# A change to a kernel

A Trainium2 kernel in raw Bass. Each change is traced through the code before it is run; then its result is given, and at the end why.

## The inputs

From the reference program:

~~~python
kernel_name = 'mk_dlrm_tower_d1_rec_r8_3235a7'
~~~

The reference program's inputs, by name, type and shape:

~~~text
r_dense_x: float32 [2048, 128]
ids: int32 [2048, 26]
tbl_0: float32 [1250, 128]
tbl_1: float32 [125000, 128]
tbl_2: float32 [1000, 128]
tbl_3: float32 [1000, 128]
tbl_4: float32 [1250, 128]
tbl_5: float32 [12500, 128]
tbl_6: float32 [12500, 128]
tbl_7: float32 [1000, 128]
tbl_8: float32 [12500, 128]
tbl_9: float32 [1000, 128]
tbl_10: float32 [1000, 128]
tbl_11: float32 [1000, 128]
tbl_12: float32 [1250, 128]
tbl_13: float32 [1250, 128]
tbl_14: float32 [12500, 128]
tbl_15: float32 [1250, 128]
tbl_16: float32 [12500, 128]
tbl_17: float32 [1250, 128]
tbl_18: float32 [1000, 128]
tbl_19: float32 [1250, 128]
tbl_20: float32 [1250, 128]
tbl_21: float32 [1000, 128]
tbl_22: float32 [1000, 128]
tbl_23: float32 [12500, 128]
tbl_24: float32 [1250, 128]
tbl_25: float32 [1000, 128]
W_top1: float32 [479, 512]
b_top1: float32 [512]
W_top2: float32 [512, 256]
b_top2: float32 [256]
W_top3: float32 [256, 1]
~~~

## The kernel

This version passes the check below.

~~~python
from contextlib import ExitStack
from itertools import product
import numpy as np
import concourse.bass as bass
from concourse import mybir
F32 = mybir.dt.float32
F32R = mybir.dt.float32r
I32 = mybir.dt.int32
ALU = mybir.AluOpType
ACT = mybir.ActivationFunctionType
P = 128
FIELDS = 26
VECS = FIELDS + 1
SLOT = 32
PER_MM = P // SLOT
QS = P // PER_MM
TILES_PER_CHUNK = 2
FGROUP = 4
LOOKED_UP = [2, 3, 7, 9, 10, 18]
GROUPS = [[0, 4, 8, 12], [1, 6, 11, 16], [13, 14, 15], [5, 17], [19, 20, 21], [22, 23, 24, 25]]
GATHERED = [f for group in GROUPS for f in group]
assert sorted(GATHERED + LOOKED_UP) == list(range(FIELDS))
BANK = 512
PAIRS = FIELDS * VECS // 2
RUNS = [[6, 7, 8, 9, 10, 12, 14, 16, 18, 20, 22, 24, 26], [1, 2, 3, 4, 5, 11, 13, 15, 17, 19, 21, 23, 25]]
RUN_PAIRS = [sum(run) for run in RUNS]
assert sorted(RUNS[0] + RUNS[1]) == list(range(1, VECS)) and all(P < n < 2 * P for n in RUN_PAIRS)
LEFT = RUN_PAIRS[1] - P
RUN_AT = [0, RUN_PAIRS[0] + max(LEFT, SLOT)]
INTER = RUN_AT[1] + RUN_PAIRS[1] - RUNS[1][-1] + SLOT
SAMPLE_STEPS = [(run[k], RUN_AT[n] + sum(run[:k])) for k in range(len(RUNS[0])) for n, run in enumerate(RUNS)]
ENDS = [1 + max(step for step, (f, at) in enumerate(SAMPLE_STEPS) if f in run and at < start + P)
        for run, start in zip(RUNS, RUN_AT)]
PAIR_STEPS = [(0, P, ENDS[0]), (RUN_AT[1], P, ENDS[1]), (P, PAIRS - 2 * P, FIELDS + 1)]
COPIED = FIELDS + 1
GRAM_M = P - SLOT + FIELDS
GRAM_Q = 8
def dlrm_tower(nc, x_cols, ids, lookup_ids, tables, w1, b1, w2, b2, w3, y):
    D, B = x_cols.shape
    T = B // P
    CHUNKS = T // TILES_PER_CHUNK
    H1, H2 = w1.shape[1], w2.shape[1]
    M1, M2 = H1 // P, H2 // P
    NCOL = TILES_PER_CHUNK * P
    SQ = TILES_PER_CHUNK * QS
    PAIR_CHUNKS = [(c, min(P, PAIRS - c)) for c in range(0, PAIRS, P)]
    assert len(PAIR_CHUNKS) == len(PAIR_STEPS)
    K1 = len(PAIR_CHUNKS) + 1
    ROWS = tables[LOOKED_UP[0]].shape[0]
    KT = -(-ROWS // P)
    KP = ROWS // KT
    assert all(tables[f].shape[0] == ROWS == KT * KP for f in LOOKED_UP)
    NL = len(LOOKED_UP)
    ONEHOTS = NL // 2
    assert NL == 2 * ONEHOTS
    x_v = x_cols.rearrange("d (t p) -> d t p", t=T)
    ids_v = ids.rearrange("(p t) f -> p t f", t=T)
    y_v = y.rearrange("(p t) o -> p (t o)", t=T)
    with ExitStack() as ctx:
        def sb(name, shape, dt=F32):
            return ctx.enter_context(nc.sbuf_tensor(name, shape, dt))
        def ps(name, shape):
            return ctx.enter_context(nc.psum_tensor(name, shape, F32))
        def sem(name):
            return ctx.enter_context(nc.semaphore(name))
        idx = [sb(f"idx{s}", [P, FIELDS], I32) for s in range(2)]
        rows = [sb(f"rows{s}", [P, len(GATHERED), D]) for s in range(2)]
        place = {f: n for n, f in enumerate(GATHERED)}
        vecs = sb("vecs", [P, TILES_PER_CHUNK, QS, PER_MM, SLOT])
        staged = [sb(f"staged{b}", [P, KT * D]) for b in range(2)]
        table_hi = sb("table_hi", [KP, NL, KT, D], F32R)
        table_lo = sb("table_lo", [KP, NL, KT, D], F32R)
        row_no_i = sb("row_no_i", [KP, KT], I32)
        row_no = sb("row_no", [KP, KT])
        ids_bc = [sb(f"ids_bc{h}", [KP, ONEHOTS, NCOL], I32) for h in range(2)]
        onehot = sb("onehot", [KP, ONEHOTS, KT, NCOL], F32R)
        gram = sb("gram", [P, FIELDS, TILES_PER_CHUNK, QS])
        inter = sb("inter", [P, TILES_PER_CHUNK, INTER])
        pairs_hi = sb("pairs_hi", [P, len(PAIR_CHUNKS), NCOL], F32R)
        pairs_lo = sb("pairs_lo", [P, len(PAIR_CHUNKS), NCOL], F32R)
        dense_next = sb("dense_next", [P, NCOL])
        dense_hi = sb("dense_hi", [P, NCOL], F32R)
        dense_lo = sb("dense_lo", [P, NCOL], F32R)
        hid1 = [sb(f"hid1_{b}", [P, NCOL]) for b in range(2)]
        hid1_hi = sb("hid1_hi", [P, M1, NCOL], F32R)
        hid1_lo = sb("hid1_lo", [P, M1, NCOL], F32R)
        hid2 = sb("hid2", [P, M2, NCOL])
        w1_hi = sb("w1_hi", [P, K1, H1], F32R)
        w1_lo = sb("w1_lo", [P, K1, H1], F32R)
        w2_hi = sb("w2_hi", [P, M1, H2], F32R)
        w2_lo = sb("w2_lo", [P, M1, H2], F32R)
        w3_sb = sb("w3_sb", [P, M2])
        b1_sb = sb("b1_sb", [P, M1])
        b2_sb = sb("b2_sb", [P, M2])
        y_sb = sb("y_sb", [P, T])
        ident = sb("ident", [P, P])
        tr_ps = [ps(f"tr_ps{b}", [P, FGROUP, P]) for b in range(2)]
        gram_ps = [ps(f"gram_ps{b}", [P, 2, BANK]) for b in range(2)]
        tower_ps = [ps(f"tower_ps{b}", [P, BANK]) for b in range(2)]
        weights_loaded = sem("weights_loaded")
        staged_loaded = [sem(f"staged_loaded{b}") for b in range(2)]
        staged_hi = sem("staged_hi")
        staged_split = sem("staged_split")
        hi_ready = sem("hi_ready")
        hid1_split = sem("hid1_split")
        row_no_done = sem("row_no_done")
        row_no_ready = sem("row_no_ready")
        ids_bc_loaded = [sem(f"ids_bc_loaded{h}") for h in range(2)]
        onehot_ready = [sem(f"onehot_ready{n}") for n in range(ONEHOTS)]
        idx_loaded = [sem(f"idx_loaded{s}") for s in range(2)]
        rows_loaded = [[sem(f"rows_loaded{s}_{g}") for g in range(len(GROUPS))] for s in range(2)]
        dense_loaded = sem("dense_loaded")
        ident_zeroed = sem("ident_zeroed")
        ident_ready = sem("ident_ready")
        pads_ready = sem("pads_ready")
        samples_up = [sem(f"samples_up{s}") for s in range(TILES_PER_CHUNK)]
        dense_ready = sem("dense_ready")
        tr_ready = sem("tr_ready")
        tr_evac = sem("tr_evac")
        gram_ready = sem("gram_ready")
        gram_evac = [sem(f"gram_evac{b}") for b in range(2)]
        tower_ready = sem("tower_ready")
        tower_evac = [sem(f"tower_evac{b}") for b in range(2)]
        y_stored = sem("y_stored")
        pool_gate = sem("pool_gate")
        pe_gate = sem("pe_gate")
        NG = len(GROUPS)
        TRS = NL + TILES_PER_CHUNK * NG
        GR = QS // GRAM_Q
        GRS = TILES_PER_CHUNK * GR
        SPLITS = 1 + len(PAIR_CHUNKS)
        def between(a, b):
            out, used = [], 0
            for n, step in enumerate(a):
                out.append(step)
                until = len(b) * (n + 1) // len(a)
                out += b[used:until]
                used = until
            return out + b[used:]
        N_P = len(PAIR_CHUNKS)
        S0, S1, S2, S3, H0 = 18, 6, 12, 26, 20
        def of(chunk, stage, *counts):
            return [(chunk, stage, *at) for at in product(*counts)]
        rows_of = lambda s: of(0, "rows", [s], range(NG))
        grams_of = lambda s: of(0, "gram", [s], range(GR))
        samples_of = lambda s: of(0, "samples", [s], range(COPIED))
        onehots_of = lambda h: of(1, "onehots", [h], range(ONEHOTS), range(KT))
        before = lambda steps: [(chunk - 1, *step) for chunk, *step in steps]
        lookups = of(1, "lookup", range(NL))
        pairs, layer1s = of(-1, "pairs", range(N_P)), of(-1, "layer1", range(M1))
        layer2s, layer3s = of(-1, "layer2", range(M2)), of(-1, "layer3", range(TILES_PER_CHUNK))
        dense_vector = of(0, "dense vector")
        START = (dense_vector
                 + between(between(before(lookups[ONEHOTS:]), rows_of(0)[:3]) + between(rows_of(0)[3:], pairs[:2]),
                           before(samples_of(1)[S2:]))
                 + between(between(grams_of(0), pairs[2:] + layer1s[:3]), onehots_of(0)[:H0]))
        ROUND = (START
                 + between(layer1s[3:] + between(rows_of(1)[:-1], layer2s), onehots_of(0)[H0:] + samples_of(0)[:S0])
                 + rows_of(1)[-1:] + layer3s + of(0, "dense")
                 + between(grams_of(1), samples_of(0)[S0:])
                 + samples_of(1)[:S1]
                 + between(lookups[:ONEHOTS], between(onehots_of(1), samples_of(1)[S1:S2])))
        own = lambda steps: [(chunk + 1, *step) for chunk, *step in steps]
        LAST = (START
                + between(layer1s[3:] + between(rows_of(1)[:-1], layer2s), samples_of(0)[:S0])
                + rows_of(1)[-1:] + layer3s + of(0, "dense")
                + between(grams_of(1), samples_of(0)[S0:])
                + of(0, "layer1 step", [N_P], range(M1))
                + samples_of(1)[:S3] + own(pairs[:1]) + samples_of(1)[S3:] + own(pairs[1:2])
                + of(0, "layer1 step", [0], range(2)) + own(pairs[2:]) + of(0, "layer1 step", [0], range(2, M1))
                + of(0, "layer1 step", range(1, N_P), range(M1)) + of(0, "layer1 sum", range(M1))
                + of(0, "layer2 step", range(M1), range(M2)) + of(0, "layer2 sum", range(M2)) + own(layer3s))
        FILL = []
        for n in range(ONEHOTS):
            FILL += of(1, "onehots", [0], [n], range(KT)) + of(1, "split", [n])
        for n in range(ONEHOTS):
            FILL += of(1, "lookup", [n]) + of(1, "onehots", [1], [n], range(KT)) + of(1, "split", [ONEHOTS + n])
        TR_USE = {tuple(at): n for n, at in enumerate(
            [at for ahead in (1, 0) for chunk, *at in ROUND if chunk == ahead and at[0] in ("lookup", "rows")])}
        assert len(TR_USE) == TRS and all(TR_USE["lookup", n] < TR_USE["rows", 0, NG - 1] for n in range(NL))
        AT_P = 0
        AT_1 = AT_P + N_P
        AT_2 = AT_1 + M1
        AT_3 = AT_2 + M2
        USES = AT_3 + 1
        assert USES % 2 == 0 and TRS % 2 == 0 and GRS % 2 == 0
        def chunks_of_w1(c, n):
            return [(w1_hi[0:n, c, :], w1_lo[0:n, c, :], w1[c * P:c * P + n, :])]
        pair_rows = [chunks_of_w1(c, size)[0] for c, (at, size) in enumerate(PAIR_CHUNKS)]
        dense_rows = (w1_hi[:, K1 - 1, :], w1_lo[:, K1 - 1, :], w1[PAIRS:PAIRS + D, :])
        LOADS = [[(table_hi[:, n].rearrange("p k d -> p (k d)"), table_lo[:, n].rearrange("p k d -> p (k d)"),
                   tables[f].rearrange("(p k) d -> p (k d)", k=KT))] for n, f in enumerate(LOOKED_UP)]
        w1_parts = pair_rows + [dense_rows]
        LOADS += [w1_parts[c:c + 2] for c in range(0, K1, 2)]
        LOADS += [[(w2_hi[:, c, :], w2_lo[:, c, :], w2[c * P:(c + 1) * P, :]) for c in range(M1)]]
        def staged_at(load):
            at = 0
            for hi, lo, src in LOADS[load]:
                rows_, cols = src.shape
                yield staged[load % 2][0:rows_, at:at + cols], hi, lo, src
                at += cols
        def staged_count(load):
            return 16 * sum(len(LOADS[n]) for n in range(load % 2, load + 1, 2))
        def gathered(g, chunks):
            return 16 * len([f for f in GROUPS[g] if f < FIELDS]) * chunks
        def transposed(s, chunks):
            return TRS * (chunks - 1) + TR_USE["rows", s, NG - 1] + 1
        def drain_bank(m):
            return gram_ps[m // 2][:, m % 2]
        def lookup_out(n):
            return tr_ps[TR_USE["lookup", n] % 2][:, 0:TILES_PER_CHUNK, :]
        block = ctx.enter_context(nc.Block())
        @block.sync
        def _(sp):
            def load_ids_bc(h, chunk):
                sp.dma_start(ids_bc[h][:], lookup_ids[h * ONEHOTS:(h + 1) * ONEHOTS, bass.ds(chunk * NCOL, NCOL)]
                             .unsqueeze(0).to_broadcast([KP, ONEHOTS, NCOL])).then_inc(ids_bc_loaded[h], 16)
            def load_next_ids_bc(h, chunk):
                sp.wait_ge(onehot_ready[ONEHOTS - 1], 2 * chunk - 1 + h)
                load_ids_bc(h, chunk)
            def load_idx(s, i):
                t = bass.ds(i * TILES_PER_CHUNK + s, 1)
                sp.dma_start(idx[s][:], ids_v[:, t, :].rearrange("p a f -> p (a f)")).then_inc(idx_loaded[s], 16)
            def load_dense(i):
                tiles = bass.ds(i * TILES_PER_CHUNK, TILES_PER_CHUNK)
                sp.dma_start(dense_next[:].rearrange("d (t p) -> d t p", t=TILES_PER_CHUNK),
                             x_v[:, tiles, :]).then_inc(dense_loaded, 16)
            def load_tiles(i):
                for s in range(TILES_PER_CHUNK):
                    sp.wait_ge(tr_ready, transposed(s, i))
                    load_idx(s, i)
                sp.wait_ge(dense_ready, i + 1)
                load_dense(i)
            load_idx(0, 0)
            load_ids_bc(0, 0)
            for n in range(len(LOADS)):
                if n >= 2:
                    sp.wait_ge(staged_split, n - 1)
                for dst, _, _, src in staged_at(n):
                    sp.dma_start(dst, src).then_inc(staged_loaded[n % 2], 16)
                if n == 1:
                    load_idx(1, 0)
                    load_dense(0)
                    load_ids_bc(1, 0)
                if n == NL:
                    load_next_ids_bc(0, 1)
            with sp.Fori(1, CHUNKS - 1) as i:
                load_next_ids_bc(1, i)
                load_tiles(i)
                load_next_ids_bc(0, i + 1)
            load_next_ids_bc(1, CHUNKS - 1)
            load_tiles(CHUNKS - 1)
            for b in range(2):
                sp.wait_ge(tower_evac[b], CHUNKS * USES // 2 + 1)
            sp.dma_start(y_v, y_sb[:]).then_inc(y_stored, 16)
            sp.wait_ge(y_stored, 16)
        @block.gpsimd
        def _(pool):
            pool.memset(ident[:], 0.0).then_inc(ident_zeroed, 1)
            pool.wait_ge(ident_zeroed, 1)
            pool.affine_select(out=ident[:], in_=ident[:], compare_op=ALU.not_equal, fill=1.0, base=0,
                               pattern=[[-1, P]], channel_multiplier=1).then_inc(ident_ready, 1)
            pool.iota(row_no_i[:], pattern=[[1, KT]], base=0, channel_multiplier=KT).then_inc(row_no_done, 1)
            def gather_tile(i, s, first=False):
                if not first:
                    pool.wait_ge(tr_ready, transposed(s, i))
                pool.wait_ge(idx_loaded[s], 16 * i + 16)
                pool.sem_inc(pool_gate)
                for g, group in enumerate(GROUPS):
                    for f in group:
                        if f < FIELDS:
                            pool.indirect_dma_start(
                                out=rows[s][:, place[f], :], out_offset=None, in_=tables[f][:, :],
                                in_offset=bass.IndirectOffsetOnAxis(ap=idx[s][:, f:f + 1], axis=0),
                            ).then_inc(rows_loaded[s][g], 16)
            for s in range(TILES_PER_CHUNK):
                gather_tile(0, s, first=True)
            with pool.Fori(1, CHUNKS) as i:
                for s in range(TILES_PER_CHUNK):
                    gather_tile(i, s)
        @block.tensor
        def _(pe):
            pe.wait_ge(ident_ready, 1)
            def look_up(i, n, first=False):
                pe.wait_ge(tr_evac, TRS * i + TR_USE["lookup", n] + 1)
                pe.wait_ge(onehot_ready[n % ONEHOTS], 2 * i + n // ONEHOTS + 1)
                if first:
                    pe.wait_ge(staged_split, n + 1)
                products = [(part, k) for part in (table_hi, table_lo) for k in range(KT)]
                for part, k in products:
                    last = nc.tensor.matmul(lookup_out(n), part[:, n, k, :], onehot[:, n % ONEHOTS, k, :],
                                            start=(part, k) == products[0], stop=(part, k) == products[-1])
                last.then_inc(tr_ready, 1)
            def transpose_rows(i, s, g):
                group = GROUPS[g]
                n = TR_USE["rows", s, g]
                pe.wait_ge(rows_loaded[s][g], gathered(g, i + 1))
                pe.wait_ge(tr_evac, TRS * i + n + 1)
                for k, f in enumerate(group):
                    last = nc.tensor.transpose(tr_ps[n % 2][:, k, :], rows[s][:, place[f], :], ident[:])
                last.then_inc(tr_ready, 1)
            def gram_products(i, s, r):
                if r == 0:
                    pe.wait_ge(tr_evac, transposed(s, i + 1) + 2)
                n = s * GR + r
                pe.wait_ge(gram_evac[n % 2], 2 * (GRS // 2 * i + n // 2 + 1))
                for k in range(GRAM_Q):
                    q = r * GRAM_Q + k
                    o = gram_ps[n % 2][0:GRAM_M, k // 4, (k % 4) * PER_MM * FIELDS:(k % 4 + 1) * PER_MM * FIELDS]
                    last = nc.tensor.matmul(o, vecs[:, s, q, :, :].rearrange("p j f -> p (j f)")[:, 0:GRAM_M],
                                            vecs[:, s, q, :, 1:VECS], start=True, stop=True)
                last.then_inc(gram_ready, 1)
            def tower_bank(i, n):
                pe.wait_ge(tower_evac[n % 2], USES // 2 * i + n // 2 + 1)
                return tower_ps[n % 2]
            def tower_evacuated(i, n):
                for b in range(2):
                    pe.wait_ge(tower_evac[b], USES // 2 * i + (n + 1 - b) // 2 + 1)
            def pairs_up(i, c):
                at, size, done = PAIR_STEPS[c]
                for up in samples_up:
                    pe.wait_ge(up, COPIED * i + done + 2)
                o = tower_bank(i, AT_P + c)
                for s in range(TILES_PER_CHUNK):
                    last = nc.tensor.transpose(o[0:size, s * P:(s + 1) * P], inter[:, s, at:at + size], ident[:])
                last.then_inc(tower_ready, 1)
            def products(out, w_hi, w_lo, x_hi, x_lo, first, last):
                nc.tensor.matmul(out, w_hi, x_hi, start=first, stop=False)
                nc.tensor.matmul(out, w_hi, x_lo, start=False, stop=False)
                return nc.tensor.matmul(out, w_lo, x_hi, start=False, stop=last)
            def layer1_step(out, c, m):
                size = PAIR_CHUNKS[c][1] if c < N_P else D
                w_hi, w_lo = (w[0:size, c, m * P:(m + 1) * P] for w in (w1_hi, w1_lo))
                x_hi, x_lo = ((pairs_hi[0:size, c, :], pairs_lo[0:size, c, :]) if c < N_P
                              else (dense_hi[:], dense_lo[:]))
                return products(out, w_hi, w_lo, x_hi, x_lo, c == N_P, c == N_P - 1)
            def layer1(i, m):
                if m == 0:
                    pe.wait_ge(dense_ready, i + 2)
                    tower_evacuated(i, AT_1)
                o = tower_bank(i, AT_1 + m)[:, 0:NCOL]
                for c in [N_P] + list(range(N_P)):
                    last = layer1_step(o, c, m)
                last.then_inc(tower_ready, 1)
            def layer2_step(out, c, m):
                w_hi, w_lo = (w[:, c, m * P:(m + 1) * P] for w in (w2_hi, w2_lo))
                return products(out, w_hi, w_lo, hid1_hi[:, c, :], hid1_lo[:, c, :], c == 0, c == M1 - 1)
            def layer2(i, m):
                if m == 0:
                    pe.wait_ge(hid1_split, M1 * (i + 1) + 2)
                o = tower_bank(i, AT_2 + m)[:, 0:NCOL]
                for c in range(M1):
                    last = layer2_step(o, c, m)
                last.then_inc(tower_ready, 1)
            def drain_layer1(i, c, m):
                if m == 0 and c == N_P:
                    pe.wait_ge(dense_ready, i + 2)
                    for b in range(2):
                        pe.wait_ge(gram_evac[b], 2 * (GRS // 2 * (i + 1) + 1))
                elif m == 0:
                    n = AT_P + c
                    pe.wait_ge(tower_evac[n % 2], USES // 2 * i + n // 2 + 2)
                last = layer1_step(drain_bank(m)[:, 0:NCOL], c, m)
                if c == N_P - 1:
                    last.then_inc(tower_ready, 1)
            def drain_layer2(i, c, m):
                if m == 0:
                    pe.wait_ge(hid1_split, M1 * i + c + 3)
                last = layer2_step(tower_ps[(AT_2 + m) % 2][:, 0:NCOL], c, m)
                if c == M1 - 1:
                    last.then_inc(tower_ready, 1)
            def layer3(i, s):
                if s == 0:
                    tower_evacuated(i, AT_3)
                o = tower_bank(i, AT_3)
                for c in range(M2):
                    last = nc.tensor.matmul(o[:, s:s + 1], hid2[:, c, s * P:(s + 1) * P], w3_sb[:, c:c + 1],
                                            start=c == 0, stop=c == M2 - 1)
                if s == TILES_PER_CHUNK - 1:
                    last.then_inc(tower_ready, 1)
            stages = {"rows": transpose_rows, "gram": gram_products, "pairs": pairs_up,
                      "layer1": layer1, "layer2": layer2, "layer3": layer3,
                      "layer1 step": drain_layer1, "layer2 step": drain_layer2}
            def take_round(i, chunks, first=False, steps=ROUND):
                for chunk, stage, *at in steps:
                    if chunk in chunks:
                        if stage == "lookup":
                            look_up(i + chunk, *at, first)
                        elif stage in stages:
                            stages[stage](i + chunk, *at)
            take_round(-1, [1], first=True, steps=FILL)
            take_round(0, [0, 1], first=True)
            pe.wait_ge(staged_split, len(LOADS))
            pe.wait_ge(weights_loaded, 16 * 3)
            with pe.Fori(1, CHUNKS - 1) as i:
                take_round(i, [-1, 0, 1])
            take_round(CHUNKS - 1, [-1, 0], steps=LAST)
        def evacuate(eng, copy, quads, relu=None, make_onehots=None, subtract=None):
            act_too = subtract is None
            def split_load(load):
                parts = list(staged_at(load))
                if act_too:
                    eng.wait_ge(staged_loaded[load % 2], staged_count(load))
                    for whole, hi, lo, _ in parts:
                        last = copy(hi, whole)
                    last.then_inc(staged_hi, 1)
                else:
                    eng.wait_ge(staged_hi, load + 1)
                    for whole, hi, lo, _ in parts:
                        last = subtract(lo, whole, hi)
                    last.then_inc(staged_split, 1)
            def evac_lookup(i, n):
                if act_too:
                    eng.wait_ge(tr_ready, TRS * i + TR_USE["lookup", n] + 1)
                    out = vecs[:, :, :, :, LOOKED_UP[n]].rearrange("p s q j -> p s j q")
                    src = lookup_out(n).rearrange("p s (j q) -> p s j q", j=PER_MM)
                    copy(out, src).then_inc(tr_evac, 1)
            def evac_rows(i, s, g):
                if not act_too:
                    return
                group = GROUPS[g]
                n = TR_USE["rows", s, g]
                step = group[1] - group[0]
                eng.wait_ge(tr_ready, TRS * i + n + 1)
                out = vecs[:, s, :, :, group[0]:group[-1] + 1:step].rearrange("p q j f -> p f j q")
                src = tr_ps[n % 2][:, 0:len(group), :].rearrange("p f (j q) -> p f j q", j=PER_MM)
                copy(out, src).then_inc(tr_evac, 1)
            def evac_gram(i, s, r, first_round):
                n = s * GR + r
                eng.wait_ge(gram_ready, GRS * i + n + 1)
                if r == 0 and not first_round:
                    eng.wait_ge(samples_up[s], COPIED * i + 2)
                for j in quads:
                    quad = slice(j * SLOT, min((j + 1) * SLOT, GRAM_M))
                    src = gram_ps[n % 2][quad, :, 0:4 * PER_MM * FIELDS].rearrange(
                        "p b (k j f) -> p b k j f", k=4, j=PER_MM)[:, :, :, j, :]
                    out = gram[quad, :, s, r * GRAM_Q:(r + 1) * GRAM_Q].rearrange("p f (b k) -> p b k f", b=2)
                    last = copy(out, src)
                last.then_inc(gram_evac[n % 2], 1)
            def samples(i, s, step):
                if step == 0:
                    for b in range(2):
                        eng.wait_ge(gram_evac[b], 2 * (GRS // 2 * i + (s + 1) * GR // 2 + 1))
                if step == FIELDS:
                    eng.wait_ge(samples_up[s], COPIED * i + step + 2)
                    made = nc.vector.tensor_copy(inter[:, s, RUN_PAIRS[0]:RUN_PAIRS[0] + LEFT],
                                                 inter[:, s, RUN_AT[1] + P:RUN_AT[1] + P + LEFT])
                else:
                    eng.wait_ge(samples_up[s], COPIED * i + step + 1)
                    f, at = SAMPLE_STEPS[step]
                    made = nc.vector.transpose(inter[:, s, at:at + SLOT], gram[:, f - 1, s, :])
                made.then_inc(samples_up[s], 1)
            def dense_vector(i):
                if act_too:
                    eng.wait_ge(dense_loaded, 16 * (i + 1))
                    copy(vecs[:, :, :, :, FIELDS].rearrange("p s q j -> p s j q"),
                         dense_next[:].rearrange("p (s j q) -> p s j q", s=TILES_PER_CHUNK, j=PER_MM))
            def keep_dense(i):
                if act_too:
                    copy(dense_hi[:], dense_next[:]).then_inc(hi_ready, 1)
                else:
                    eng.wait_ge(hi_ready, SPLITS * i + 1)
                    subtract(dense_lo[:], dense_next[:], dense_hi[:]).then_inc(dense_ready, 1)
            def evac_tower(i, stage, at):
                stage, *draining = stage.split()
                if "step" in draining:
                    return
                n = {"pairs": AT_P, "layer1": AT_1, "layer2": AT_2, "layer3": AT_3}[stage] + at
                o = drain_bank(at) if stage == "layer1" and draining else tower_ps[n % 2]
                if stage == "pairs":
                    size = PAIR_CHUNKS[at][1]
                    src = o[0:size, 0:NCOL]
                    hi, lo = (part[0:size, at, :] for part in (pairs_hi, pairs_lo))
                    if act_too:
                        eng.wait_ge(tower_ready, USES * i + n + 1)
                        copy(hi, src).then_inc(hi_ready, 1)
                    else:
                        eng.wait_ge(hi_ready, SPLITS * i + at + 2)
                        subtract(lo, src, hi).then_inc(tower_evac[n % 2], 1)
                    return
                if stage == "layer1":
                    bias = b1_sb[:, at:at + 1]
                    if act_too:
                        eng.wait_ge(tower_ready, USES * i + n + 1)
                        relu(hid1_hi[:, at, :], o[:, 0:NCOL], bias)
                        eng.wait_ge(hid1_split, M1 * i + at + 1)
                        relu(hid1[at % 2][:], o[:, 0:NCOL], bias).then_inc(tower_evac[n % 2], 1)
                    else:
                        eng.wait_ge(tower_evac[n % 2], USES // 2 * i + n // 2 + 2)
                        subtract(hid1_lo[:, at, :], hid1[at % 2][:], hid1_hi[:, at, :]).then_inc(hid1_split, 1)
                    return
                if not act_too:
                    return
                if stage == "layer2":
                    eng.wait_ge(tower_ready, USES * i + n + 1)
                    relu(hid2[:, at, :], o[:, 0:NCOL], b2_sb[:, at:at + 1]).then_inc(tower_evac[n % 2], 1)
                elif at == TILES_PER_CHUNK - 1:
                    eng.wait_ge(tower_ready, USES * i + AT_3 + 1)
                    copy(y_sb[:, bass.ds(i * TILES_PER_CHUNK, TILES_PER_CHUNK)],
                         tower_ps[AT_3 % 2][:, 0:TILES_PER_CHUNK]).then_inc(tower_evac[AT_3 % 2], 1)
            def take_round(i, chunks, first=False, steps=ROUND):
                weights = iter(range(NL, len(LOADS)) if first else [])
                for chunk, stage, *at in steps:
                    if chunk not in chunks:
                        continue
                    if stage == "rows":
                        evac_rows(i, *at)
                    elif stage == "gram":
                        evac_gram(i, *at, first)
                        if (load := next(weights, None)) is not None:
                            split_load(load)
                    elif stage == "split":
                        split_load(*at)
                    elif stage == "dense vector":
                        dense_vector(i)
                    elif stage == "dense":
                        keep_dense(i)
                    elif stage == "lookup":
                        evac_lookup(i + chunk, *at)
                    elif stage not in ("samples", "onehots"):
                        evac_tower(i + chunk, stage, at[0])
                    elif not act_too:
                        {"samples": samples, "onehots": make_onehots}[stage](i + chunk, *at)
            if act_too:
                for _ in range(2):
                    eng.sem_inc(tr_evac)
                for b in range(2):
                    eng.sem_inc(tower_evac[b])
            else:
                for s in range(TILES_PER_CHUNK):
                    for _ in range(2):
                        eng.sem_inc(samples_up[s])
                for _ in range(2):
                    eng.sem_inc(hid1_split)
                eng.sem_inc(dense_ready)
            for b in range(2):
                eng.sem_inc(gram_evac[b])
            take_round(-1, [1], steps=FILL)
            eng.wait_ge(pads_ready, 3)
            eng.wait_ge(weights_loaded, 16 * 3)
            take_round(0, [0, 1], first=True)
            with eng.Fori(1, CHUNKS - 1) as i:
                take_round(i, [-1, 0, 1])
            take_round(CHUNKS - 1, [-1, 0], steps=LAST)
        @block.vector
        def _(dve):
            def copy(o, a):
                return nc.vector.tensor_copy(o, a)
            for s in range(TILES_PER_CHUNK):
                nc.vector.memset(vecs[:, s, :, :, VECS:SLOT], 0.0).then_inc(pads_ready, 1)
            dve.wait_ge(pads_ready, TILES_PER_CHUNK)
            nc.vector.memset(gram[P - SLOT:P, :, :, :], 0.0).then_inc(pads_ready, 1)
            dve.wait_ge(row_no_done, 1)
            nc.vector.tensor_copy(row_no[:], row_no_i[:]).then_inc(row_no_ready, 1)
            dve.wait_ge(row_no_ready, 1)
            def make_onehots(i, h, o, k):
                if h == 1 and k == 0:
                    dve.wait_ge(tr_ready, TRS * i + TR_USE["lookup", o] + 1)
                if o == 0 and k == 0:
                    dve.wait_ge(ids_bc_loaded[h], 16 * (i + 1))
                made = nc.vector.tensor_scalar(onehot[:, o, k, :], ids_bc[h][:, o, :], row_no[:, k:k + 1], None,
                                               ALU.is_equal)
                if k == KT - 1:
                    made.then_inc(onehot_ready[o], 1)
            def subtract(o, a, b):
                return nc.vector.tensor_tensor(o, a, b.bitcast(F32), ALU.subtract)
            evacuate(dve, copy, [0], make_onehots=make_onehots, subtract=subtract)
        @block.scalar
        def _(act):
            with nc.allow_non_contiguous_dma(reason="biases and W_top3 one value per partition"):
                act.dma_start(w3_sb[:], w3.rearrange("(c p) o -> p (c o)", p=P)).then_inc(weights_loaded, 16)
                act.dma_start(b1_sb[:], b1.rearrange("(c p) -> p c", p=P)).then_inc(weights_loaded, 16)
                act.dma_start(b2_sb[:], b2.rearrange("(c p) -> p c", p=P)).then_inc(weights_loaded, 16)
            def copy(o, a):
                return nc.scalar.activation(o, a, ACT.Copy)
            def relu(o, a, bias):
                return nc.scalar.activation(o, a, ACT.Relu, bias=bias)
            evacuate(act, copy, [1, 2, 3], relu=relu)
def kernel(**inputs):
    import numpy as _np
    import concourse.bacc as _bacc
    from concourse import mybir as _mybir
    from concourse.bass_utils import run_bass_kernel_spmd as _run
    nc = _bacc.Bacc("TRN2", target_bir_lowering=False, num_devices=1)
    arrays, aps = {}, {}
    for name, a in inputs.items():
        a = _np.ascontiguousarray(a)
        arrays[f"in_{name}"] = a
        aps[name] = nc.dram_tensor(f"in_{name}", a.shape, _mybir.dt.from_np(a.dtype), kind="ExternalInput").ap()
    order = _np.ascontiguousarray(inputs["ids"]).reshape(P, -1, FIELDS)[:, :, LOOKED_UP].transpose(2, 1, 0)
    arrays["in_lookup_ids"] = _np.ascontiguousarray(order).reshape(len(LOOKED_UP), -1)
    lookup_ids = nc.dram_tensor("in_lookup_ids", arrays["in_lookup_ids"].shape, _mybir.dt.int32, kind="ExternalInput").ap()
    x = _np.ascontiguousarray(inputs["r_dense_x"]).reshape(P, -1, inputs["r_dense_x"].shape[1]).transpose(2, 1, 0)
    arrays["in_x_cols"] = _np.ascontiguousarray(x).reshape(x.shape[0], -1)
    x_cols = nc.dram_tensor("in_x_cols", arrays["in_x_cols"].shape, _mybir.dt.float32, kind="ExternalInput").ap()
    first_row = [a * FIELDS - a * (a - 1) // 2 for a in range(VECS)]
    runs = [[first_row[a] + f - a - 1 for f in run for a in range(f)] for run in RUNS]
    rows = runs[0][:P] + runs[1][:P] + runs[0][P:] + runs[1][P:]
    rows += range(PAIRS, PAIRS + P)
    arrays["in_W_top1"] = _np.ascontiguousarray(inputs["W_top1"])[rows]
    y = nc.dram_tensor("out_y", (inputs["ids"].shape[0], 1), _mybir.dt.float32, kind="ExternalOutput").ap()
    dlrm_tower(nc, x_cols, aps["ids"], lookup_ids, [aps[f"tbl_{f}"] for f in range(FIELDS)],
               aps["W_top1"], aps["b_top1"], aps["W_top2"], aps["b_top2"], aps["W_top3"], y)
    return _run(nc, [arrays], core_ids=[0]).results[0]["out_y"]
~~~

## The check

Each version is built for the chip and then run in the instruction-level simulator with its race detector on. The run must end, and the outputs must be finite and agree with the reference within bounds. A version can fail by a data race, a semaphore race, a deadlock, NaN or inf, wrong values, a read of memory that it has not written, or a refusal by the build. The simulator fills memory that was never written with NaN and refuses most reads of bytes that still belong to an earlier tile.

## Change 1, to the kernel above

~~~diff
--- before.py
+++ after.py
@@ -138,7 +138,7 @@
                 used = until
             return out + b[used:]
         N_P = len(PAIR_CHUNKS)
-        S0, S1, S2, S3, H0 = 18, 6, 12, 26, 20
+        S0, S1, S2, S3, H0 = 18, 6, 12, 24, 20
         def of(chunk, stage, *counts):
             return [(chunk, stage, *at) for at in product(*counts)]
         rows_of = lambda s: of(0, "rows", [s], range(NG))
~~~

### Trace

1. The diff has one hunk, in the tuple of cut points. `S3` goes from 26 to 24 and `S0, S1, S2, H0` stay. `S3` is used only in `LAST`: `samples_of(1)[:S3] + own(pairs[:1]) + samples_of(1)[S3:] + own(pairs[1:2])`. This places the pair-0 step among the samples of tile 1 in the last round. It touches `samples_up`, `hi_ready`, `tower_evac[0]`, `inter`, `tower_ps[0]` and `pairs_lo`.

2. Which queues change? PE ignores "samples", since that name is not in its `stages`, so its order stays pairs 0, pairs 1, and so on. ACT ignores it too, through `elif not act_too`. Only the Vector queue moves: the subtract of pairs 0 now comes after samples 0..23 instead of 0..25, and samples 24, 25 and 26 follow it. `ROUND` and `FILL` do not change, and neither does the PE's `TR_USE`, which is built from `ROUND`.

3. Can Vector block on pairs 0 while PE needs a sample not yet issued? `RUNS[0]` has prefix sums 0, 6, 13, 21, 30, 40, 52, 66, 82, 100, 120, 142, 166 and total 192. With step = 2k, `at < 128` holds to k=10, step 20, so `ENDS[0]` = 21. `RUNS[1]` has total 159, LEFT = 31, and `RUN_AT[1]` = 192 + 32 = 224. Its prefixes are 0, 1, 3, 6, 10, 15, 26, 39, 54, 71, 90, 111, 134. The last below 128 is k=11, step 23, so `ENDS[1]` = 24.

4. PE pairs 0 waits `samples_up >= 27*i + 21 + 2`. Each `samples_up` starts at 2, and after s steps of chunk i it reads 27i + 2 + s. With 24 steps issued it reaches 27i + 26, and 27i + 23 is needed. Tile 0 has finished all 27 by then, because `samples_of(0)[S0:]` sits earlier in `LAST`. The wait is met with three steps to spare.

5. The rest of that chain: PE reaches pairs 0 after `layer1 step` for `N_P`, which waits `dense_ready` and both `gram_evac` at `2*(GRS//2*(i+1)+1)`. Those come from `keep_dense` and the grams of tile 1, all ahead of the moved subtract on Vector. ACT then waits `tower_ready` and copies, raising `hi_ready` to 4i + 2, which is what Vector waits for. No link needs samples 24..26, so no cycle forms.

6. Pairs 1 needs 24 steps, value 27i + 26, already reached before Vector stops at pairs 0. PE and ACT may therefore run pairs 1 early, into `tower_ps[1]`. Its `hi_ready` increment can push the count past 4i + 2, but ACT issues its increments in chunk order, so the pair-0 copy has come first. Pairs 2 needs 27 steps, which come before its own subtract on Vector.

7. Can the later samples overwrite something being transposed? Step 24 writes `inter` 166..197, step 25 writes 358..389, and step 26 copies 352..382 into 192..222. Pairs 0 reads 0..127 and pairs 1 reads 224..351. They are disjoint. Pairs 2 reads 128..222 and waits for value 27i + 29, all 27 steps.

8. Do the samples after the subtract keep their own order? Step 24 overlaps step 22 (142..173) and waits 27i + 25, i.e. steps 0..22 done. Step 25 overlaps step 23 (335..366) and waits 27i + 26, steps 0..23 done. Step 26 waits 27i + 28, all 26 before it. These are semaphore waits, not queue position, so the warning in the Trainium skill, "VectorE: DVE Perf Modes", that the DRAIN does not make a same-engine read-after-write safe, is answered.

9. Does the subtract race now that it is earlier? It reads `tower_ps[0]` after ACT's copy has completed through `hi_ready`. PE may be writing `tower_ps[1]`, a different bank; the Trainium skill, "PSUM — Partial Sum Buffer", finds different banks clean. PE reuses `tower_ps[0]` for pairs 2 only after `tower_evac[0]`. Old `pairs_lo` readers, layer 1 of the previous chunk, precede pairs 0 in PE order, and PE completes matmuls in that order.

10. `tower_evac[0]`: the `layer1 step` for c=0 waits `USES//2*i + 2`. The next increment there is pairs 2, whose PE transpose is behind that step, so only the moved subtract can meet it. The `layer1 step` outputs go to `gram_ps`, which samples never read; they read SBUF `gram`, and step 26 reads `inter`.

11. Weighing: nothing is left open. The riskiest access is the moved pair-0 subtract at Vector position 24, a possible deadlock, and `ENDS[0]` = 21 <= 24 closes it. The overlap of `inter` writes with PE reads closes on disjoint columns. The forecast is that the version passes, with samples merely reordered behind one subtract.

Verdict before the run: it passes the check (chance of passing: 96 in 100).

### Result

The version passed the check.

## Why change 1 passed

A near version deadlocked:

~~~text
DeadlockException: Deadlock detected!
simulate(): machine quiescent with 29 timeline(s) still parked — deadlock:
  core 0 I-146: parked on SemWait { wait: SyncWait { sync_type: semaphore, id: 141, ant_name: Some("tower_evac0"), wait_mode: sem_ge_imm, wait_value: Some(41), wait_reg: None }, receive_overhead_ns: 0 }
  core 0 I-1512: parked on SemWait { wait: SyncWait { sync_type: semaphore, id: 133, ant_name: Some("samples_up1"), wait_mode: sem_ge_imm, wait_value: Some(212), wait_reg: None }, receive_overhead_ns: 12 }
[cut]
~~~

From that version to this one:

~~~diff
--- before.py
+++ after.py
@@ -139,5 +139,5 @@
             return out + b[used:]
         N_P = len(PAIR_CHUNKS)
-        S0, S1, S2, S3, H0 = 18, 6, 12, 20, 20
+        S0, S1, S2, S3, H0 = 18, 6, 12, 24, 20
         def of(chunk, stage, *counts):
             return [(chunk, stage, *at) for at in product(*counts)]
~~~

In `LAST`, Vector runs `samples_of(1)[:S3]` and then the subtract of `own(pairs[:1])`. That subtract waits on `hi_ready` from ACT, ACT waits on `tower_ready` from PE, and `pairs_up` for c=0 waits `samples_up >= COPIED * i + done + 2`. The rule is in the code: Vector must issue at least `ENDS[0]` sample steps of tile 1 before that subtract. `RUNS[0]` starts a run at 120 (k=10, step 20) and the next at 142, so `ENDS[0]` is 21 and the wait is for 27i + 23. With `S3` = 24 the count reaches 27i + 26. Samples 24 to 26 still order themselves by their own `samples_up` waits, and write `inter` columns that pairs 0 and 1 do not read.

The near version had 20 steps, one short. Its message shows a wait on `samples_up1` for 212, which is 27·7 + 23, the last chunk's pair-0 wait. After 20 steps the count is 211. Vector, ACT and PE then wait in a ring. The wait of `tower_evac0` for 41 fits SP's final wait, `CHUNKS * USES // 2 + 1` with 8 chunks and `USES` = 10, and is likely a consequence. A semaphore wait of this kind would also hang a chip; that was not run there.

The trace in hindsight. The forecast was right. Steps 3 and 4 decided it: `ENDS[0]` = 21 recounts correctly, the wait is for 27i + 23, and 24 steps give 27i + 26, three to spare. The near version's 212 confirms the same sum at i = 7. Steps 7 and 8 recount too: step 24 writes 166..197, step 25 writes 358..389, and step 26 fills 192..222. The pass settles the doubts about a cycle and about the reordered subtract, for the simulator only. No step rested on a left-out line.

To carry over. When a cut point moves a consumer step among the producer steps of one in-order queue, compute how many producer steps the consumer's upstream wait needs and check that at least that many stand before the cut.
